# A change to a kernel

A Trainium2 kernel in raw Bass. Each change is traced through the code before it is run; then its result is given, and at the end why.

## The inputs

From the reference program:

~~~python
kernel_name = 'mk_seq_postln_d2_jaxref_r4_8a5948'
~~~

The reference program's inputs, by name, type and shape:

~~~text
L0_attn_x: float32 [4, 1024, 256]
L0_attn_Wq: float32 [256, 256]
L0_attn_Wk: float32 [256, 256]
L0_attn_Wv: float32 [256, 512]
L0_attn_Wg: float32 [256, 512]
L0_attn_Wgk1: float32 [256, 16]
L0_attn_Wgk2: float32 [16, 256]
L0_attn_bgk2: float32 [256]
L0_attn_Wo: float32 [512, 256]
L0_attn_rms_w: float32 [128]
L0_ffn_ln_gamma: float32 [256]
L0_ffn_ln_beta: float32 [256]
L0_ffn_router_w: float32 [8, 256]
L0_ffn_gate_up_w: float32 [8, 1536, 256]
L0_ffn_down_w: float32 [8, 256, 768]
L0_ffn_shared_gate_up_w: float32 [512, 256]
L0_ffn_shared_down_w: float32 [256, 256]
L1_attn_Wq: float32 [512, 256]
L1_attn_bq: float32 [512]
L1_attn_Wk: float32 [512, 256]
L1_attn_bk: float32 [512]
L1_attn_Wv: float32 [256, 256]
L1_attn_bv: float32 [256]
L1_attn_Wo: float32 [256, 256]
L1_attn_bo: float32 [256]
L1_attn_head_norm_w: float32 [16, 16]
L1_attn_lq1: float32 [16, 16]
L1_attn_lk1: float32 [16, 16]
L1_attn_lq2: float32 [16, 16]
L1_attn_lk2: float32 [16, 16]
L1_ffn_Wr: float32 [256, 8]
L1_ffn_Wi: float32 [8, 256, 256]
L1_ffn_Wo: float32 [8, 256, 256]
~~~

## The kernel

This version passes the check below. Parts that the changes do not touch are left out, as marked.

~~~python
from collections import namedtuple
from contextlib import ExitStack
import numpy as np
import concourse.bass as bass
from concourse import mybir
F32 = mybir.dt.float32
BF16 = mybir.dt.bfloat16
F32R = mybir.dt.float32r
I32 = mybir.dt.int32
U32 = mybir.dt.uint32
NT = 71
ALU = mybir.AluOpType
# ... lines 13 to 16 left out
class Step:
    def __init__(self, sem):
        self.sem, self.n = sem, 0
    def on(self, ins):
        ins.then_inc(self.sem, 1)
        self.n += 1
        return self.n
# ... lines 24 to 40 left out
def layernorm_stats(e, step, ST, MV, tiles):
# ... lines 42 to 44 left out
    for i in range(len(tiles)):
        e.wait_ge(step.sem, first + i)
        a = e.bn_aggr(MV[:, i, :], ST[:, i, :])
    return a
def rsqrt(e, step, K, dst, src, tmp, scale, col):
    n = step.on(e.activation(tmp, src, ACT.Ln, bias=K.EPS[:, col:col + 1], scale=scale))
    e.wait_ge(step.sem, n)
    return e.activation(dst, tmp, ACT.Exp, scale=-0.5)
# ... lines 53 to 58 left out
def gla(nc, A, K, PS, D, own):
    ctx = ExitStack()
    S = GLA(K.banks[0])
# ... lines 62 to 86 left out
    ST8 = sb("S", [128, 2, 2, 4, 128])
# ... lines 88 to 129 left out
    def pool(e):
        for d, z in ((XG, 1.0), (QG, 0.0), (KZ, 0.0), (AT, 0.0), (ST8, 0.0), (NALL, 0.0)):
            e.memset(d[:], z).then_inc(S.g_cleared, 1)
        for t in range(9):
            u = t - 1
            if t < 8:
                for h in HALF:
# ... lines 137 to 141 left out
                    e.tensor_tensor(KG[:, h, :].rearrange("p (c s) -> p c s", s=64), KD[:, h, :].rearrange("p (c s) -> p c s", s=64),
                                    lastc, ALU.mult).then_inc(S.kg, 1)
                for b in QUAD:
# ... lines 145 to 147 left out
                    e.tensor_tensor(SG[:, b, :], SG[:, b, :], RMS[:], ALU.mult).then_inc(S.sg, 1)
            if t > 0:
# ... lines 150 to 153 left out
                e.wait_ge(own.pool.sem, n)
                e.tensor_tensor(nav[:, :, u, :], nav[:, :, u, :], BET[:].unsqueeze(1).to_broadcast([128, 4, 256]), ALU.add).then_inc(S.nr, 1)
    def act(e):
        def explog():
            e.preload_act_table_set("natural_log_exp_and_others")
        for t in range(9):
            u = t - 1
            bank = turned[t]
            if t == 0:
                e.wait_ge(S.g_xt0, 16)
                e.activation(XTH[:], XTS[0][:], ACT.Copy).then_inc(S.xhi, 1)
                e.wait_ge(S.g_ld_w, 64)
                for n in "qkvg":
                    e.activation(WH[n][0][:], raw[n], ACT.Copy).then_inc(S.whi, 1)
            if t < 8:
# ... lines 169 to 173 left out
                e.activation(XG[0:16, :], PS[0:16, bank[0], :], ACT.Copy).then_inc(S.xg, 1)
                explog()
                for p in HALF:
                    kb, c = bank[5 + p], slice(512 * p, 512 * p + 512)
# ... lines 178 to 183 left out
                    e.wait_ge(own.act.sem, n)
                    n = own.act.on(e.activation(GE[:, c], GA[:, c], ACT.Exp, scale=-1.0))
                    e.wait_ge(own.act.sem, n)
                    e.activation(GA[:, c], GE[:, c], ACT.Ln, bias=K.EPS[:, 2:3]).then_inc(S.ga, 1)
                for b in QUAD:
# ... lines 189 to 191 left out
                    e.activation(V[:, b, :], PS[:, bank[(7, 0, 5, 6)[b]], :], ACT.Copy).then_inc(S.vv, 1)
            if t > 0:
                for b in QUAD:
# ... lines 195 to 199 left out
                    e.activation(YT[:, 4 * b:4 * b + 4, :], PS[:, bank[(7, 0, 5, 6)[b]], :].rearrange("p (h s) -> p h s", h=4), ACT.Copy).then_inc(S.yt, 1)
            if t < 8:
                for h in HALF:
                    kb = bank[(7, 0)[h]]
# ... lines 204 to 207 left out
                    e.activation(EP[:, h, :], PS[:, kb, :], ACT.Exp).then_inc(S.ep, 1)
                    if t > 0:
                        e.wait_ge(S.kd, 2 * t)
                    e.activation(EM[:, h, :], PS[:, kb, :], ACT.Exp, scale=-1.0).then_inc(S.em, 1)
# ... lines 212 to 225 left out
            if t < 8:
# ... lines 227 to 232 left out
                if t < 7:
                    e.wait_ge(xt_ld[(t + 1) % 2], nth(t + 1))
                    e.wait_ge(S.pe_g, 4 * t + 4)
                    e.activation(XTH[:], XTS[(t + 1) % 2][:], ACT.Copy).then_inc(S.xhi, 1)
# ... lines 237 to 239 left out
            if t < 8:
                for b in QUAD:
                    for hd in QUAD:
# ... lines 243 to 245 left out
                        if b + hd:
                            e.wait_ge(own.act.sem, n)
                        n = own.act.on(e.activation(SQ[:], PS[:, bank[(3, 4, 7, 0)[b]], 128 * hd:128 * hd + 128], ACT.Square, accum_out=SS[:, 4 * b + hd:4 * b + hd + 1]))
                e.wait_ge(own.act.sem, n)
                rsqrt(e, own.act, K, SR[:], SS[:], SL[:], 1.0 / 128, 0).then_inc(S.sr, 1)
    def dve(e):
        ln_free = [0]
        for t in range(9):
# ... lines 254 to 262 left out
            if t < 8:
# ... lines 264 to 270 left out
                for h in HALF:
# ... lines 272 to 287 left out
                    e.tensor_tensor(KD[:, h, :], PS[:, bank[3 + h], :], EM[:, h, :], ALU.mult).then_inc(S.kd, 1)
# ... lines 289 to 296 left out
            if t < 8:
                for h in HALF:
                    for p in HALF:
# ... lines 300 to 310 left out
                        a.then_inc(S.at, 1)
            if t > 0:
# ... lines 313 to 315 left out
                e.wait_ge(own.dve.sem, n)
# ... lines 317 to 331 left out
            if t < 8:
                for c in HALF:
                    if c == 1 and t > 0:
                        turn_out()
                    for h in HALF:
                        for b in QUAD:
# ... lines 338 to 344 left out
                            e.scalar_tensor_tensor(out=ST8[:, 1 - c, h, b, :], in0=ST8[:, c, h, b, :], scalar=ecol,
                                                   in1=PS[:, bank[5 + h], 128 * b:128 * b + 128], op0=ALU.mult, op1=ALU.add).then_inc(S.ss, 1)
# ... lines 347 to 361 left out
    def pe(e):
# ... lines 363 to 365 left out
        for t in range(9):
# ... lines 367 to 442 left out
            if t < 8:
# ... lines 444 to 460 left out
                for b in QUAD:
# ... lines 462 to 468 left out
                    else:
                        e.wait_ge(S.at, 4 * t + b - 1)
# ... lines 471 to 473 left out
                for b in QUAD:
                    e.wait_ge(S.at, 4 * t + 4)
# ... lines 476 to 492 left out
            if t < 8:
                for c in HALF:
                    if c == 1 and t > 0:
                        turn_out()
                    for h in HALF:
# ... lines 498 to 502 left out
                        for b in QUAD:
                            for hh in HALF:
                                hd = 2 * h + hh
# ... lines 506 to 508 left out
                    for b in QUAD:
                        for h in HALF:
# ... lines 511 to 514 left out
                            for hh in HALF:
                                hd = 2 * h + hh
# ... lines 517 to 536 left out
class Vector:
    def __init__(self, e, step):
        self.e, self.step, self.n = e, step, 0
    def wait(self):
        if self.n:
            self.e.wait_ge(self.step.sem, self.n)
    def put(self, ins):
        self.n = self.step.on(ins)
# ... lines 545 to 551 left out
UP8 = lambda m: m.unsqueeze(2).to_broadcast([128, 32, 8])
# ... lines 553 to 555 left out
def choose_after(v, K, C):
    b3 = [128, 32, 8]
    def top(m, oh, r):
        v.red(m[:], C.PB[:], ALU.max)
        v.tt(C.T8[:], C.PB[:], UP8(m[:]), ALU.is_equal)
        v.tt(C.T8[:], C.T8[:], K.IREV[:].unsqueeze(1).to_broadcast(b3), ALU.mult)
# ... lines 562 to 565 left out
    v.put(v.e.reciprocal(C.R1[:], C.M2[:]))
    v.tt(C.PB[:], C.PB[:], UP8(C.R1[:]), ALU.mult)
    top(C.M1, C.OH, C.R1)
    v.wait()
    v.put(v.e.scalar_tensor_tensor(out=C.PB[:], in0=C.OH[:], scalar=-2.0, in1=C.PB[:], op0=ALU.mult, op1=ALU.add))
    top(C.M2, C.LG, C.R1)
def choice(sb, tag):
    t = [sb(n + tag, [128, 32, 8]) for n in ("LG", "PB", "OH", "T8")] + [sb(n + tag, [128, 32]) for n in ("M1", "M2", "R1")]
    return namedtuple("Choice", "LG PB OH T8 M1 M2 R1")(*t)
# ... lines 575 to 577 left out
def moe(nc, A, K, PS, D, own, before):
    ctx = ExitStack()
    S = MOE(K.banks[1])
    sb = lambda n, s, d=F32: ctx.enter_context(nc.sbuf_tensor(n, s, d))
# ... lines 582 to 584 left out
    WALL = sb("WALL", [128, 8 * 4608])
# ... lines 586 to 602 left out
    at = lambda c, n, k: WALL[:, 7 * 4608 + c:7 * 4608 + c + n].rearrange("p (k n) -> p k n", k=k)
    SGU, SNT, SDN, SHS, XR0 = at(0, 1024, 2), at(1024, 1024, 2), at(2048, 512, 2), at(2560, 1024, 2), at(3584, 1024, 4)
# ... lines 605 to 610 left out
    ctx.close()
    def sp(e):
# ... lines 613 to 617 left out
        def expert(x, c0=0, c1=4608):
            e.dma_start(WALL[:, 4608 * x + c0:4608 * x + c1], A["we"][x][:, c0:c1]).then_inc(S.m_ld_we, 16)
# ... lines 620 to 657 left out
    def pool(e):
# ... lines 659 to 664 left out
        clear(e, K, K.banks[0], 1)
    def act(e):
        leave(e, K, before)
        def turned(t):
            for k in HALF:
# ... lines 670 to 672 left out
                e.activation(SNT[:, k, :], PS[:, k, :], ACT.Copy).then_inc(S.snt, 1)
# ... lines 674 to 691 left out
        for s in range(NT + 1):
            if s > 0:
# ... lines 694 to 697 left out
                e.activation(HB[:, 768:1536], PS[:, b0:b0 + 2, :].rearrange("p k s -> p (k s)")[:, 0:768], ACT.Copy).then_inc(S.ht, 1)
# ... lines 699 to 704 left out
    def dve(e):
        leave(e, K, before)
        v = Vector(e, own.dve)
        def hidden(t):
            for f in HALF:
# ... lines 710 to 713 left out
                e.tensor_tensor(SHS[:, f, :], PS[:, 3 + 2 * f, :], SU, ALU.mult).then_inc(S.shs, 1)
        def added(t):
            for p in HALF:
                kb = (7, 0)[p] if t == 0 else 6 + p
                e.wait_ge(S.pe_sdn, 2 * t + p + 1)
                e.wait_ge(xr_ld[t % 2], nth(t))
                e.tensor_tensor(XR[t % 2][:, 2 * p:2 * p + 2, :], XR[t % 2][:, 2 * p:2 * p + 2, :],
                                PS[:, kb, :].rearrange("p (b d) -> p b d", b=2), ALU.add).then_inc(S.sxa, 1)
# ... lines 722 to 728 left out
        e.tensor_tensor(CC, C.OH[:], C.LG[:], ALU.add).then_inc(S.chosen, 1)
# ... lines 730 to 736 left out
        for x in range(8):
            n = own.dve.on(e.tensor_tensor_scan(INC[:, :, x], ONE[:, 0:32], TOT[:, :, x], 0.0, ALU.mult, ALU.add))
# ... lines 739 to 741 left out
        v.put(e.tensor_tensor(C32, INC[:, 31, :].unsqueeze(2).to_broadcast([128, 8, 32]), CNT[:, 0:32].unsqueeze(1).to_broadcast([128, 8, 32]), ALU.is_gt))
        v.red(TL[:], C32, ALU.add)
        v.wait()
        v.put(e.tensor_tensor_scan(IT[:], ONE[:, 0:8], TL[:], 0.0, ALU.mult, ALU.add))
# ... lines 746 to 750 left out
        v.put(e.scalar_tensor_tensor(out=POS, in0=BT[:].unsqueeze(1).to_broadcast([128, 32, 8]), scalar=128.0, in1=POS, op0=ALU.mult, op1=ALU.add))
        for k, oh in enumerate((C.OH, C.LG)):
            v.tt(C.T8[:], oh[:], POS, ALU.mult)
# ... lines 754 to 757 left out
        v.tt(CT, IT[:].unsqueeze(1).to_broadcast([128, 72, 8]), CNT[:, 32:104].unsqueeze(2).to_broadcast([128, 72, 8]), ALU.is_le)
        v.red(TE[:], CT, ALU.add)
        v.wait()
        v.put(e.tensor_scalar(TE[:], TE[:], 7.0, 4608.0, ALU.min, ALU.mult))
# ... lines 762 to 766 left out
        v.put(e.reciprocal(GT[0][:], GT[1][:]))
        v.tt(GT[1][:], C.R1[:], GT[0][:], ALU.mult)
# ... lines 769 to 779 left out
        for s in range(NT + 1):
            if s < NT:
# ... lines 782 to 787 left out
                e.tensor_tensor(HI, gu[:, 768:1536], SI[:], ALU.mult).then_inc(S.hh, 1)
# ... lines 789 to 795 left out
    def pe(e):
# ... lines 797 to 799 left out
        def turn(t):
            for k in HALF:
                if t > 0:
                    e.wait_ge(S.snt, 2 * t - 1 + k)
                if t == 2 and k == 0:
                    e.wait_ge(S.sxa, 2)
                for b in QUAD:
                    a = e.transpose(PS[:, k, 128 * b:128 * b + 128], nav[:, b, t, 128 * k:128 * k + 128], idn[:])
                a.then_inc(S.pe_snt, 1)
# ... lines 809 to 820 left out
        def down(t):
            e.wait_ge(S.shs, 2 * t + 2)
            for p in HALF:
                kb = (7, 0)[p] if t == 0 else 6 + p
                if t == 0 and p == 1:
                    e.wait_ge(S.snt, 3)
                elif t == 1:
# ... lines 828 to 831 left out
                elif t > 1:
                    e.wait_ge(S.sxa, 2 * t - 1 + p)
                for j in HALF:
                    b = 2 * p + j
                    for f in HALF:
                        a = e.matmul(PS[:, kb, 256 * j:256 * j + 256], SHS[:, f, 128 * b:128 * b + 128], SDN[:, f, :], start=f == 0, stop=f == 1)
                a.then_inc(S.pe_sdn, 1)
        turn(0)
        up(0)
        turn(1)
# ... lines 842 to 848 left out
        for t in range(1, 8):
            if t < 7:
                turn(t + 1)
# ... lines 852 to 854 left out
        def turn_rows(s):
# ... lines 856 to 858 left out
            elif s == 0:
# ... lines 860 to 908 left out
def feed(n):
    if n < 6:
        g, i = 0, n
    else:
        g, i = (n - 6) // 7 + 1, (n - 6) % 7
        if g == 8:
            return "turn", 7, 0
        if i == 2:
            return "turn", g - 1, 0
        i -= i > 2
    return ("sum", g, i) if i < 4 else (("root", "norm")[i - 4], g, 0)
def rope(nc, A, K, PS, D, own, before):
    ctx = ExitStack()
    S = ROPE(K.banks[0])
    sb = lambda n, s, d=F32: ctx.enter_context(nc.sbuf_tensor(n, s, d))
# ... lines 924 to 949 left out
    ctx.close()
    def sp(e):
# ... lines 952 to 973 left out
        for i in range(32):
# ... lines 975 to 978 left out
            if i % 4 == 3:
                b, q = i // 8, i // 4 % 2
                e.wait_ge(S.r_val, i // 2 + 1)
                e.dma_start(D.VP[b][:, 4 * q:4 * q + 4, :], VS[q][:]).then_inc(vs_st[q], 16)
        store(31)
    def pool(e):
# ... lines 985 to 995 left out
        clear(e, K, K.banks[1], 2)
# ... lines 997 to 1007 left out
    def act(e):
        leave(e, K, before)
        def bring(n):
            what, g, _ = feed(n)
# ... lines 1012 to 1014 left out
            if what == "turn":
                c = slice(512 * g, 512 * g + 512)
                for k in HALF:
                    e.wait_ge(S.pe_rx, 2 * g + k + 1)
                    e.activation(XH[:, k, c], PS[:, 6 + k, :], ACT.Copy).then_inc(S.r_xhi, 1)
        def high(i):
# ... lines 1021 to 1023 left out
            e.activation(PP[i % NP][:, 0, :, :], TT[i % NP][:, 0:2, :], ACT.Copy).then_inc(S.r_hi, 1)
# ... lines 1025 to 1028 left out
        for i in HALF:
            e.activation(SQW[i], WW[i], ACT.Square).then_inc(S.r_sqw, 1)
            n = own.act.on(e.activation(BQK[i], BQK[i], ACT.Abs))
        e.wait_ge(own.act.sem, n)
        e.sem_inc(S.r_ab, 1)
        for i in HALF:
            e.activation(WWH[i][:], WW[i], ACT.Copy).then_inc(S.r_wwhi, 1)
        e.wait_ge(S.r_mxw, 4)
        n = own.act.on(e.activation(RW[:], MW[:], ACT.Ln, scale=256.0))
        e.wait_ge(own.act.sem, n)
        e.activation(RW[:], RW[:], ACT.Exp, scale=0.5).then_inc(S.r_rtw, 1)
# ... lines 1040 to 1043 left out
        e.activation(CS[1][:], CS[0][:], ACT.Copy, scale=CQ[:, 1:2]).then_inc(S.r_cs, 1)
        e.wait_ge(S.r_cs, 1)
        e.activation(CS[0][:], CS[0][:], ACT.Copy, scale=CQ[:, 0:1]).then_inc(S.r_cs, 1)
        e.activation(WVH[:], WV1[:], ACT.Copy).then_inc(S.r_vhi, 1)
# ... lines 1048 to 1053 left out
    def dve(e):
        leave(e, K, before)
        def bring(n):
            what, g, i = feed(n)
            xs = [X[:, 4 * g + j, :] for j in range(4)]
            if what == "sum":
                t = 4 * g + i
                for k in HALF:
# ... lines 1062 to 1070 left out
                    e.scalar_tensor_tensor(out=X[:, t, :], in0=YG[z][:], scalar=GT[k][:, t:t + 1],
                                           in1=(XL[g % 2][:, i, :], X[:, t, :])[k], op0=ALU.mult, op1=ALU.add).then_inc(S.r_cmb, 1)
# ... lines 1073 to 1078 left out
            if what == "turn":
# ... lines 1080 to 1101 left out
        n = own.dve.on(e.scalar_tensor_tensor(out=BD[:], in0=RW[:], scalar=1e-15, in1=MB[:], op0=ALU.add, op1=ALU.add))
        e.wait_ge(own.dve.sem, n)
        n = own.dve.on(e.reciprocal(CQ[:], BD[:]))
        e.scalar_tensor_tensor(out=K.SCL[:], in0=BD[:, 0:1], scalar=0.25 * 2.0 / LARGEST / LARGEST, in1=BD[:, 1:2], op0=ALU.mult, op1=ALU.mult)
        e.wait_ge(own.dve.sem, n)
        e.tensor_scalar(CQ[:], CQ[:], LARGEST / 2.0 ** 0.5, None, ALU.mult).then_inc(S.r_cq, 1)
# ... lines 1108 to 1115 left out
        for i in range(32):
            b, qi, c, hf = place(i)
            ka = 2 * (i % 3)
            for h in HALF:
                for o, f in ((0, h), (1, 1 - h)):
# ... lines 1121 to 1124 left out
                    a = e.scalar_tensor_tensor(out=TT[i % NP][:, 2 * o + h, :], in0=PS[:, ka + o, :], scalar=BB[:, qi, 2 * c + o:2 * c + o + 1],
                                               in1=CS[qi][:, f, 512 * hf:512 * hf + 512], op0=ALU.add, op1=ALU.mult)
# ... lines 1127 to 1131 left out
            if i % 4 == 3:
                j = i // 4
                for h in HALF:
# ... lines 1135 to 1139 left out
                    e.tensor_tensor(
                        VS[hf][:, 2 * h:2 * h + 2, 0:272].rearrange("p i (h d) -> p i h d", d=17)[:, :, :, 0:16],
                        PS[:, 6 + h, :].rearrange("p (i h d) -> p i h d", i=2, d=16),
                        BV[:].rearrange("p (h d) -> p h d", d=16).unsqueeze(1).to_broadcast([128, 2, 16, 16]), ALU.add).then_inc(S.r_val, 1)
        low(31)
    def pe(e):
        leave(e, K, before)
        idn = K.IDN
        def bring(n):
            what, g, _ = feed(n)
            if what == "turn":
                for k in HALF:
# ... lines 1152 to 1154 left out
                    elif g > 1:
# ... lines 1156 to 1167 left out
        for i in range(32):
# ... lines 1169 to 1184 left out
            if i % 4 == 3:
                j = i // 4
                for h in HALF:
# ... lines 1188 to 1190 left out
                    elif j == 5:
# ... lines 1192 to 1199 left out
                    a.then_inc(S.pe_val, 1)
    def done(e):
        e.wait_ge(K.cleared, 2)
        e.wait_ge(S.r_lo, 32)
        e.wait_ge(S.r_val, 16)
        for z in range(NP):
            e.wait_ge(pp_st[z], 16 * ((32 - z + NP - 1) // NP))
        for s in vs_st:
# ... lines 1208 to 1214 stand in the diff
def attention(nc, A, K, PS, D, own, before, keep):
    ctx = ExitStack()
    S = ATT(K.banks[1])
    s4 = lambda n, s, d=F32: keep.enter_context(nc.sbuf_tensor(n, s, d))
    sb = lambda n, s, d=F32: ctx.enter_context(nc.sbuf_tensor(n, s, d))
    X = K.X
    NE = 4
    IDB, MR = s4("IDB", [128, 128], BF16), s4("MR", [128, 128], BF16)
    WO1 = s4("WO1", [128, 2, 256])
    BO, HN = s4("BO", [128, 256]), s4("HN", [128, 2])
    L1, L2, NL = s4("L1", [128, 16]), s4("L2", [128, 16]), s4("NL", [128, 16])
    NM = [s4(f"NM{i}", [128, 2, 2, 2, 8]) for i in range(2)]
    MP = [s4(f"MP{i}", [32, 2, 128], F16) for i in range(2)]
# ... lines 1228 to 1234 stand in the diff
    KS = [sb(f"KS{i}", [128, 2, 1024], F16) for i in range(4)]
    VP = [sb(f"VP{i}", [128, 8, 288]) for i in range(2)]
    E = sb("E", [128, NE, 4, 512])
    LQ = OB[:].rearrange("p i d -> p (i d)").rearrange("p (a d) -> p a d", d=256)
    OTT = OB[:].rearrange("p i d -> p (i d)").rearrange("p (k s) -> p k s", k=2)
    li = 0.8 - 0.6 * 1.0
    ctx.close()
    qk_ld = (S.a_qk0, S.a_qk1, S.a_qk2, S.a_qk3)
    row_ld = (S.a_row0, S.a_row1, S.a_row2, S.a_row3)
    vp_ld = (S.a_vp0, S.a_vp1)
# ... lines 1245 to 1249 left out
    unit_of = dict(zip(slots, range(19)))
    NU = len(units)
    blocks = [(p, kt) for p in HALF for kt in range(4 * p + 4)]
    def tail(w):
        return (w - 9) // 8 if w >= 9 and w % 8 == 1 else None
    turns = {}
    order = []
    def turn(key, sem, value):
        n = len(order)
        turns[key] = (2 * (n % 2), order[n - 2] if n > 1 else None)
        order.append((sem, value))
    for w in range(-2, 32):
        for s in range(24):
            if w + 2 < 32 and s in unit_of:
                turn(("max", w + 2, s), S.mx, NU * (w + 2) + unit_of[s] + 1)
# ... lines 1265 to 1271 stand in the diff
                    for k in HALF:
                        turn(("join", b, k), S.pj, 2 * b + k + 1)
                if s in (8, 13):
                    q = s // 13
# ... lines 1276 to 1282 stand in the diff
        turn(("out", 3, q), S.op, 7 + q)
    pairs_free = order[-2:]
    pv = lambda k: PS[:, k:k + 2, :]
    flat2 = lambda k: pv(k).rearrange("p k s -> p (k s)")
    singles = (4, 5, 6)
    def span(m):
        p, kt = blocks[m % 12]
        q0 = max(128 * kt, 512 * p)
        return p, kt, q0, 512 * p + 512 - q0
    def sp(e):
        before.done(e)
        e.dma_start(E[:, 0, 0, 0:128], A["c_mrc"]).then_inc(S.a_ld_m, 16)
# ... lines 1295 to 1298 left out
        def fetch(v):
            b, g = v // 8, v % 8
            if v > 3:
                e.wait_ge(S.pe_av, 12 * (v - 3))
# ... lines 1303 to 1308 left out
        def put_rows(v):
            e.wait_ge(S.mlow, v + 1)
# ... lines 1311 to 1314 left out
        def values(b):
            if b > 1:
                e.wait_ge(S.pe_av, 96 * (b - 1))
            e.dma_start(VP[b % 2][:], D.VP[b]).then_inc(vp_ld[b % 2], 16)
# ... lines 1319 to 1330 left out
    def pool(e):
        before.done(e)
        for i in (1, 3):
            for x in HALF:
                e.memset(KS[i][64 * x + 32:64 * x + 64], MAXUNIT).then_inc(S.ones_k, 1)
        e.wait_ge(S.ones_k, 8)
        e.wait_ge(S.a_ld_w, 48)
        for b in QUAD:
# ... lines 1339 to 1344 stand in the diff
            e.tensor_tensor(OA[b % 2][:, :, 32 * g:32 * g + 32].rearrange("p i (h d) -> p i h d", d=16), O1[:], O2[:], ALU.add).then_inc(S.oa, 1)
        def square(b, i):
            e.wait_ge(S.oa, 8 * b + 8)
            if b > 0:
                e.wait_ge(S.pe_op, 2 * b)
            else:
                e.wait_ge(S.lam2, 2)
            e.tensor_tensor(OB[:, i, :], OA[b % 2][:, i, :], OA[b % 2][:, i, :], ALU.mult).then_inc(S.sq1, 1)
        def scale(b, i):
            oh = OA[b % 2][:].rearrange("p i (h d) -> p (i h) d", d=16)
            e.wait_ge(S.rt, b + 1)
            e.tensor_tensor(oh[:, 16 * i:16 * i + 16, :], oh[:, 16 * i:16 * i + 16, :],
                            MS[:, 16 * i:16 * i + 16].unsqueeze(2).to_broadcast([128, 16, 16]), ALU.mult).then_inc(S.osc1, 1)
        for w in range(32):
            for s in range(24):
                m = 12 * w + s // 2
                p, kt, q0, n = span(m)
                if s % 2 and q0 == 128 * kt:
# ... lines 1363 to 1377 stand in the diff
        for i in (0, 2, 4, 6):
            scale(3, i)
    def roots(e, b):
        e.wait_ge(S.ms, b + 1)
        rsqrt(e, own.act, K, MS[:], MS[:], ML[:], 1.0 / 16, 1).then_inc(S.rt, 1)
    def join_out(e, b):
        for k in HALF:
            kb, _ = turns["join", b, k]
            e.wait_ge(S.pe_pj, 2 * b + k + 1)
            e.wait_ge(S.ms, b + 1)
            e.activation(OTT[:, k, :], flat2(kb), ACT.Copy).then_inc(S.pj, 1)
    def root4(e, b, q):
        e.wait_ge(S.mv4, 2 * b + q + 1)
        rsqrt(e, own.act, K, K.RS[:, 0:4], K.MV[:, 0:4, 1], K.LV[:, 0:4], 1.0, 0).then_inc(S.rs4, 1)
    def act(e):
        before.done(e)
        e.preload_act_table_set("natural_log_exp_and_others")
        e.activation(IDB[:], K.IDN[:], ACT.Copy).then_inc(S.idb, 1)
        e.wait_ge(S.a_ld_m, 16)
        e.activation(MR[:], E[:, 0, 0, 0:128], ACT.Copy).then_inc(S.mr, 1)
        for i, (d, s) in enumerate(((L1, S.lam1), (L2, S.lam2))):
            e.wait_ge(s, (1, 2)[i])
            e.activation(d[:], d[:], ACT.Exp).then_inc(S.lamx, 1)
        def put_rows(v):
            kb, _ = turns["rows", v]
            e.wait_ge(S.pe_nm, v + 1)
            if v > 1:
                e.wait_ge(row_ld[v % 4 - 2], 64 * ((v - 2) // 4 + 1))
            e.activation(MP[v % 2][:, 0, :], PS[0:32, kb, 0:128], ACT.Copy, scale=-1.0 / MAXUNIT).then_inc(S.mhi, 1)
        for w in range(-2, 32):
            for s in range(24):
                if w >= 0:
                    m = 12 * w + s // 2
                    p, kt, q0, n = span(m)
                    for x in HALF:
                        i = 48 * w + 2 * s + x
                        e.wait_ge(S.pe_sc, i + 1)
                        if m >= NE:
                            e.wait_ge(S.pe_av, m - NE + 1)
                        elif i == 0:
                            e.wait_ge(S.mr, 1)
                        e.activation(E[:, m % NE, 2 * (s % 2) + x, 0:n], PS[:, singles[i % 3], 0:n], ACT.Exp, scale=K.SCL[:]).then_inc(S.ex, 1)
                    if s == 11:
                        e.wait_ge(S.pe_av, 12 * w + 4)
# ... lines 1422 to 1430 stand in the diff
                    if s == 5:
                        join_out(e, b)
                    if s in (10, 15):
# ... lines 1434 to 1454 stand in the diff
            e.wait_ge(S.sq2, 4)
        e.tensor_reduce(MS[:], OB[:].rearrange("p i (h d) -> p (i h) d", d=16), AX, ALU.add).then_inc(S.ms, 1)
    def out_add(e, b, q):
        kb, _ = turns["out", b, q]
        t0 = 8 * b + 4 * q
        e.wait_ge(S.pe_op, 2 * b + q + 1)
        e.wait_ge(S.bo, b + 1)
        e.tensor_tensor(X[:, t0:t0 + 4, :], X[:, t0:t0 + 4, :], pv(kb).rearrange("p k (i d) -> p (k i) d", i=2), ALU.add).then_inc(S.op, 1)
        e.wait_ge(S.op, 2 * b + q + 1)
        layernorm_stats(e, own.dve, K.ST, K.MV, [X[:, t0 + i, :] for i in range(4)]).then_inc(S.mv4, 1)
    def norm_x(e, b, q):
        xs = [X[:, 8 * b + 4 * q + i, :] for i in range(4)]
        e.wait_ge(S.rs4, 2 * b + q + 1)
        layernorm_apply(e, K, xs, xs)[-1].then_inc(S.xd, 1)
    def dve(e):
# ... lines 1470 to 1474 left out
        n = own.dve.on(e.tensor_tensor(LQ[:, 0, :], LQ[:, 0, :], LQ[:, 1, :], ALU.mult))
        e.tensor_tensor(LQ[:, 2, :], LQ[:, 2, :], LQ[:, 3, :], ALU.mult).then_inc(S.lam2, 1)
        e.wait_ge(own.dve.sem, n)
# ... lines 1478 to 1481 left out
        n = own.dve.on(e.scalar_tensor_tensor(out=NL[:], in0=L2[:], scalar=-li, in1=L1[:], op0=ALU.add, op1=ALU.subtract))
        e.wait_ge(own.dve.sem, n)
        e.wait_ge(S.a_ld_w, 48)
        for k in HALF:
            e.tensor_scalar(WO1[:, k, :], WO1[:, k, :], HN[:, k:k + 1], 1.0 - li, ALU.mult, ALU.mult).then_inc(S.hnw, 1)
        def maximum(v, s):
            u = unit_of[s]
            parts = units[u]
            i, y, c0, n = parts[0]
            kb, _ = turns["max", v, s]
            nm = NM[v % 2][:, int(i > 3 and c0 == 0)]
            e.wait_ge(S.pe_mx, NU * v + u + 1)
            if v > 1 and u == 0:
                e.wait_ge(S.pe_nm, v - 1)
            both = nm.rearrange("p x y i -> p (x y) i")
            if len(parts) == 1:
                src, dst = pv(kb)[:, :, 0:n], nm[:, :, y, i]
            elif len(parts) == 2:
                src, dst = flat2(kb).rearrange("p (j s) -> p j s", j=4), both[:, :, i]
            else:
                src, dst = flat2(kb).rearrange("p (j t s) -> p j t s", j=4, t=2), both[:, :, 0:8:4]
            e.tensor_reduce(dst, src, AX, ALU.max).then_inc(S.mx, 1)
        def put_rows(v):
            kb, _ = turns["rows", v]
            e.wait_ge(S.mhi, v + 1)
            e.scalar_tensor_tensor(out=MP[v % 2][:, 1, :], in0=PS[0:32, kb, 0:128], scalar=-1.0 / MAXUNIT, in1=MP[v % 2][:, 0, :],
                                   op0=ALU.mult, op1=ALU.subtract).then_inc(S.mlow, 1)
        def combine(v):
# ... lines 1510 to 1533 stand in the diff
                    if s in (8, 13):
                        out_add(e, b, s // 13)
                    if s in (12, 17):
# ... lines 1537 to 1544 stand in the diff
        e.wait_ge(S.ot0, v + 1)
        e.wait_ge(S.ot1, v + 1)
        for i in range(8):
            a = e.transpose(PS[:, kb + i // 4, 128 * (i % 4):128 * (i % 4) + 128], OT[:, 128 * i:128 * i + 128], K.IDN[:])
        a.then_inc(S.pe_hd, 1)
    def pe_join(e, b):
        for k in HALF:
            kb, free = turns["join", b, k]
            e.wait_ge(*free)
            e.wait_ge(S.osc1, 8 * b + (8 if b < 3 else 4))
            if b == 3:
                e.wait_ge(S.osc2, 4)
            for i in range(8):
                a = e.transpose(PS[:, kb + i // 4, 128 * (i % 4):128 * (i % 4) + 128], OA[b % 2][:, i, 128 * k:128 * k + 128], K.IDN[:])
            a.then_inc(S.pe_pj, 1)
    def pe_out(e, b, q):
        kb, free = turns["out", b, q]
        e.wait_ge(*free)
        e.wait_ge(S.pj, 2 * b + 2)
        e.wait_ge(S.hnw, 2)
        for i in QUAD:
            t = 4 * q + i
            o = PS[:, kb + i // 2, 256 * (i % 2):256 * (i % 2) + 256]
            for k in HALF:
                a = e.matmul(o, OTT[:, k, 128 * t:128 * t + 128], WO1[:, k, :], start=k == 0, stop=k == 1)
# ... lines 1570 to 1594 stand in the diff
            q, k = QS[v % 4], KS[v % 4]
            if free:
                e.wait_ge(*free)
            e.wait_ge(qk_ld[v % 4], 128 * (v // 4 + 1))
            for z, (i, y, c0, n) in enumerate(parts):
                for x in HALF:
                    r = slice(64 * x, 64 * x + 48)
                    a = e.matmul(PS[:, kb + x, n * z:n * z + n], q[r, y, 128 * i:128 * i + 128], k[r, y, c0:c0 + n], start=True, stop=True, skip_group_check=True)
            if c0 + n < 128 * (i + 1):
                a.then_inc(S.pe_mx, 1)
        def masks(v, s):
            parts = units[unit_of[s]]
            kb, _ = turns["max", v, s]
            i, y, c0, n = parts[0]
            if c0 + n < 128 * (i + 1):
                return
            if v == 0 and unit_of[s] < 9:
                e.wait_ge(S.idb, 1)
                e.wait_ge(S.mr, 1)
            for x in HALF:
                o = PS[:, kb + x, 0:n * len(parts)].rearrange("p (z s) -> p z s", s=n)[:, :, n - 128:n]
                a = e.matmul(o, IDB[:], MR[:].unsqueeze(1).to_broadcast([128, len(parts), 128]), start=False, stop=True, skip_group_check=True)
            a.then_inc(S.pe_mx, 1)
        def put_rows(v):
            kb, free = turns["rows", v]
            e.wait_ge(*free)
            e.wait_ge(S.mxc, v + 1)
            e.transpose(PS[0:32, kb, 0:128], NM[v % 2][:, 0].rearrange("p x y i -> p (x y i)"), K.IDN[:]).then_inc(S.pe_nm, 1)
        for w in range(-2, 32):
            for s in range(24):
                if w >= 0:
                    m = 12 * w + s // 2
                    p, kt, q0, n = span(m)
                    y = s % 2
                    for x in HALF:
                        i = 48 * w + 2 * s + x
                        r = slice(64 * x, 64 * x + 50)
                        if i > 2:
                            e.wait_ge(S.ex, i - 2)
                        e.wait_ge(row_ld[w % 4], 64 * (w // 4 + 1))
                        if i == 0:
                            e.wait_ge(S.ones_k, 8)
                        e.matmul(PS[:, singles[i % 3], 0:n], KS[w % 4][r, y, 128 * kt:128 * kt + 128], QS[w % 4][r, y, q0:q0 + n],
# ... lines 1638 to 1650 stand in the diff
                    pe_heads(e, w - 1)
                if tail(w) is not None:
                    b = tail(w)
                    if s == 5:
                        pe_join(e, b)
                    if s in (8, 13):
                        pe_out(e, b, s // 13)
# ... lines 1658 to 1664 stand in the diff
    return stage, namedtuple("Parts", parts)(**parts)
MIX = group("""x_ld_w x_ld_r x_st0 x_st1 pe_tx tx zhi zlo pe_jn chi clo pe_lg2 lgs2 probs2 wts1 wts2 comb pe_y yadd mv5 rs5 yn""")
def mix(nc, A, K, PS, D, own, out, at, keep):
    S = MIX(K.banks[2])
    T = at.S
    X, OA, OB = K.X, at.OA, at.OB
    sb = lambda n, s, d=F32: keep.enter_context(nc.sbuf_tensor(n, s, d))
    RW2 = sb("RW2", [128, 2, 8])
# ... lines 1673 to 1688 left out
    for i, (what, n, k) in enumerate(kinds):
# ... lines 1690 to 1693 left out
    def free_of(key):
        bank, i = uses[key]
        return kinds[i - 3] if i > 2 else (T.ex, 32 * 48 - 2 + i)
    def sp(e):
        e.wait_ge(T.pe_av, 384)
# ... lines 1699 to 1707 left out
    def act(e):
        def turned(n, k):
            bank, _ = uses["x", n, k]
# ... lines 1711 to 1713 left out
            if k == 0:
# ... lines 1715 to 1717 left out
                else:
                    e.wait_ge(T.pe_pj, 6)
            e.activation(xf[:, k, :], PS[:, bank, :], ACT.Copy).then_inc(S.tx, 1)
            if k == 1:
                e.wait_ge(S.tx, 2 * n + 2)
                e.activation(ZH[:, :, c], xf, ACT.Copy).then_inc(S.zhi, 1)
        def join(x):
            bank, _ = uses["join", x, 0]
            e.wait_ge(S.pe_jn, x + 1)
            e.activation(CH[:, :, x, :], PS[:, bank, :].rearrange("p (m o) -> p m o", m=2), ACT.Copy).then_inc(S.chi, 1)
        for n in range(6):
            turned(n, 0)
            turned(n, 1)
            if n == 3:
                at.roots(e, 3)
# ... lines 1733 to 1735 left out
        at.join_out(e, 3)
        at.root4(e, 3, 0)
        at.root4(e, 3, 1)
# ... lines 1739 to 1746 left out
    def dve(e):
# ... lines 1748 to 1752 left out
        def join(x):
            bank, _ = uses["join", x, 0]
            e.wait_ge(S.chi, x + 1)
            e.tensor_tensor(CL[:, :, x, :], PS[:, bank, :].rearrange("p (m o) -> p m o", m=2), CH[:, :, x, :].bitcast(F32), ALU.subtract).then_inc(S.clo, 1)
        def square(i):
            e.wait_ge(T.oa, 32)
            e.wait_ge(T.pe_op, 6)
            e.tensor_tensor(OB[:, i, :], OA[1][:, i, :], OA[1][:, i, :], ALU.mult).then_inc(T.sq2, 1)
        def scale(i):
            oh = OA[1][:].rearrange("p i (h d) -> p (i h) d", d=16)
            e.wait_ge(T.rt, 4)
            e.tensor_tensor(oh[:, 16 * i:16 * i + 16, :], oh[:, 16 * i:16 * i + 16, :],
                            at.MS[:, 16 * i:16 * i + 16].unsqueeze(2).to_broadcast([128, 16, 16]), ALU.mult).then_inc(T.osc2, 1)
        for n in range(6):
            turned(n)
            join(n)
            if n in (1, 2):
                square(4 * n - 3)
                square(4 * n - 1)
                if n == 2:
                    at.means(e, 3)
            if n in (4, 5):
                scale(4 * n - 15)
                scale(4 * n - 13)
        join(6)
        join(7)
        at.out_add(e, 3, 0)
        at.norm_x(e, 3, 0)
        at.out_add(e, 3, 1)
        at.norm_x(e, 3, 1)
# ... lines 1783 to 1790 left out
        v.tt(C.OH[:], C.OH[:], UP8(C.M1[:]), ALU.mult)
        v.tt(C.LG[:], C.LG[:], UP8(C.M2[:]), ALU.mult)
        v.tt(COMB[:], C.OH[:], C.LG[:], ALU.add)
        v.wait()
        for n in range(8):
            for i in QUAD:
                t = 4 * n + i
                for ep in QUAD:
                    g = 16 * n + 4 * i + ep
                    e.wait_ge(S.pe_y, g + 1)
                    for j in HALF:
                        if 2 * ep + j:
                            v.wait()
                        a = e.scalar_tensor_tensor(out=X[:, t, :], in0=PS[:, g % 7, 256 * j:256 * j + 256], scalar=COMB[:, t, 2 * ep + j:2 * ep + j + 1],
                                                   in1=X[:, t, :], op0=ALU.mult, op1=ALU.add)
# ... lines 1806 to 1814 left out
            else:
                e.wait_ge(T.pe_op, 8)
            layernorm_apply(e, K, xs, [YO[n % 2][:, i, :] for i in range(4)])[-1].then_inc(S.yn, 1)
    def pe(e):
        idn = K.IDN
        def turned(n, k):
            bank, _ = uses["x", n, k]
            e.wait_ge(*free_of(("x", n, k)))
            e.wait_ge(T.xd, n + 1)
# ... lines 1824 to 1826 left out
        def join(x):
            bank, _ = uses["join", x, 0]
# ... lines 1829 to 1834 left out
        def logits(n):
            e.wait_ge(S.tx, 2 * n + 2)
            if n == 0:
                e.wait_ge(T.ot1, 32)
                e.wait_ge(S.x_ld_r, 16)
            for i in QUAD:
                for k in HALF:
                    a = e.matmul(pl[:, 4 * n + i, :], XF[n % 2][:, k, 128 * i:128 * i + 128], RW2[:, k, :], start=k == 0, stop=k == 1)
            a.then_inc(S.pe_lg2, 1)
        for n in range(6):
# ... lines 1845 to 1852 stand in the diff
        at.pe_join(e, 3)
        at.pe_out(e, 3, 0)
        at.pe_out(e, 3, 1)
        for n in (6, 7):
            turned(n, 0)
            turned(n, 1)
        for n in (6, 7):
            logits(n)
        for n in range(8):
            for i in QUAD:
                ts = slice(128 * (4 * n + i), 128 * (4 * n + i) + 128)
                for ep in QUAD:
                    g = 16 * n + 4 * i + ep
                    if g == 0:
                        for s, val in (*at.pairs_free, *last_free):
# ... lines 1868 to 1875 left out
                    a.then_inc(S.pe_y, 1)
    return namedtuple("Stage", "pe dve act pool sp")(pe, dve, act, lambda e: None, sp)
def program(nc, A, out):
    with ExitStack() as ctx:
        PS = ctx.enter_context(nc.psum_tensor("PS", [128, 8, 512], F32))
        sb = lambda n, s, d=F32, c=ctx: c.enter_context(nc.sbuf_tensor(n, s, d))
        small = dict(IDN=sb("IDN", [128, 128]), EPS=sb("EPS", [128, 4]), ST=sb("ST", [128, 4, 6]), MV=sb("MV", [128, 4, 2]),
                     LV=sb("LV", [128, 4]), RS=sb("RS", [128, 4]), IREV=sb("IREV", [128, 8]), SCL=sb("SCL", [128, 1]),
# ... lines 1884 to 1890 stand in the diff
        dram = lambda n, s, d=F32: nc.dram_tensor(n, s, d, kind="Internal").ap()
        D = dict(XS=dram("xs_sorted", (128 * NT, 256)), YS=dram("ys_sorted", (128 * NT, 256)), XR=dram("x_resid", (128, 32, 256)),
                 PARTS=dram("parts", (2, 4, 2, 4, 128, 1024), F16), VP=dram("values", (4, 128, 8, 288)))
        D = namedtuple("Dram", D)(**D)
        own = {n: Step(ctx.enter_context(nc.semaphore(f"own_{n}"))) for n in ("dve", "act", "pool")}
        own = namedtuple("Own", own)(**own)
        st_gla = gla(nc, A, K, PS, D, own)
        st_moe = moe(nc, A, K, PS, D, own, st_gla)
# ... lines 1899 to 1905 left out
        with nc.Block() as block:
            @block.sync
            def _(e):
# ... lines 1909 to 1911 left out
            def _(e):
# ... lines 1913 to 1915 left out
            def _(e):
# ... lines 1917 to 1919 left out
            def _(e):
# ... lines 1921 to 1923 left out
            def _(e):
# ... lines 1925 to 1991 left out
~~~

## The check

Each version is built for the chip and then run in the instruction-level simulator with its race detector on. The run must end, and the outputs must be finite and agree with the reference within bounds. A version can fail by a data race, a semaphore race, a deadlock, NaN or inf, wrong values, a read of memory that it has not written, or a refusal by the build. The simulator fills memory that was never written with NaN and refuses most reads of bytes that still belong to an earlier tile. The race detector takes semaphore waits and drains, with what follows from them, as order. Queue order serves between TensorE's matmuls and transposes, except in the row-tile case below; on another engine it does not order a compute instruction's write after an earlier compute instruction's read, whatever the distance. It also counts as data races, when nothing orders them, two engines on one PSUM bank and 32-partition quadrant, reads included; two matmuls from different row tiles of one tiling mode into one bank and quadrant; and two Pool instructions in which different Q7 cores both read or both write the same 16 partitions, the cores being counted from each operand's start partition. A wait on an engine's compute instruction covers its earlier compute instructions. Most reads of SBUF or PSUM bytes last written under another tensor's name are refused, padding included.

## Change 1, to the kernel above

~~~diff
--- before.py
+++ after.py
@@ -1208,7 +1208,7 @@
             e.wait_ge(s, 64)
     return namedtuple("Stage", "pe dve act pool sp done")(pe, dve, act, pool, sp, done)
 ATT = group("""a_ld_m a_ld_w a_ld_lq a_qk0 a_qk1 a_qk2 a_qk3 a_row0 a_row1 a_row2 a_row3 a_vp0 a_vp1
-    pe_mx mx mxc pe_nm mhi mlow pe_sc ex sel pe_av ot0 ot1 pe_hd hd oa sq1 sq2 ms rt osc1 osc2 pe_pj pj pe_op op mv4 rs4 xd
+    pe_mx mx mxc pe_nm mhi mlow pe_sc ex sel pe_av ot0 ot1 pe_hd ohs rcp nlr hd oa sq1 sq2 ms rt osc1 osc2 pe_pj pj pe_op op mv4 rs4 xd
     ones_k lam1 lam2 lamx nlam hnw bo idb mr""")
 LAG = 2
 MAXUNIT = 2.0 ** 15
@@ -1228,7 +1228,8 @@
     OT = s4("OT", [128, 1024])
     OA = [s4(f"OA{i}", [128, 8, 256]) for i in range(2)]
     OB = s4("OB", [128, 8, 256])
-    RC = s4("RC", [128, 8, 4])
+    RC = s4("RC", [128, 8, 2, 2])
+    OH = [s4(f"OH{i}", [128, 8, 2, 2, 17]) for i in range(2)]
     O1, O2 = s4("O1", [128, 8, 2, 16]), s4("O2", [128, 8, 2, 16])
     MS, ML = s4("MS", [128, 128]), s4("ML", [128, 128])
     QS = [sb(f"QS{i}", [128, 2, 1024], F16) for i in range(4)]
@@ -1265,7 +1266,7 @@
             if w >= 1 and s == 2 and w + 1 < 32:
                 turn(("rows", w + 1), S.mlow, w + 2)
             if w >= 1 and s == 6:
-                turn(("heads", w - 1), S.hd, w)
+                turn(("heads", w - 1), S.ohs, w)
             if tail(w) is not None:
                 b = tail(w)
                 if s == 5:
@@ -1276,7 +1277,7 @@
                     turn(("out", b, q), S.op, 2 * b + q + 1)
         if w < 0:
             turn(("rows", w + 2), S.mlow, w + 3)
-    turn(("heads", 31), S.hd, 32)
+    turn(("heads", 31), S.ohs, 32)
     for k in HALF:
         turn(("join", 3, k), S.pj, 7 + k)
     for q in HALF:
@@ -1339,6 +1340,15 @@
             e.tensor_tensor(X[:, 8 * b:8 * b + 8, :], X[:, 8 * b:8 * b + 8, :], BO[:].unsqueeze(1).to_broadcast([128, 8, 256]), ALU.add).then_inc(S.bo, 1)
         def add_heads(v):
             b, g = v // 8, v % 8
+            b4 = [128, 8, 2, 16]
+            o = OH[v % 2]
+            e.wait_ge(S.rcp, v + 1)
+            e.tensor_tensor(RC[:, :, :, 1], RC[:, :, :, 1], NL[:, 2 * g:2 * g + 2].unsqueeze(1).to_broadcast([128, 8, 2]), ALU.mult).then_inc(S.nlr, 1)
+            if v > 0:
+                e.wait_ge(S.oa, v)
+            e.tensor_tensor(O1[:], o[:, :, :, 0, 0:16], RC[:, :, :, 0].unsqueeze(3).to_broadcast(b4), ALU.mult)
+            e.wait_ge(S.nlr, v + 1)
+            e.tensor_tensor(O2[:], o[:, :, :, 1, 0:16], RC[:, :, :, 1].unsqueeze(3).to_broadcast(b4), ALU.mult).then_inc(S.hd, 1)
             e.wait_ge(S.hd, v + 1)
             if b > 1 and g == 0:
                 e.wait_ge(S.pe_pj, 2 * (b - 1))
@@ -1363,15 +1373,14 @@
                     e.wait_ge(S.ex, 4 * m + 4)
                     e.affine_select(out=E[:, m % NE, :, 0:128], in_=E[:, m % NE, :, 0:128], pattern=[[0, 4], [1, 128]],
                                     compare_op=ALU.is_ge, fill=0.0, base=0, channel_multiplier=-1).then_inc(S.sel, 1)
-                if w >= 1 and s == 6:
+                if w >= 1 and s == 10:
                     add_heads(w - 1)
                 if w >= 8 and w % 8 == 0:
-                    if 7 <= s < 15:
-                        square(w // 8 - 1, s - 7)
-                    if s >= 20:
-                        scale(w // 8 - 1, s - 20)
+                    if 11 <= s < 19:
+                        square(w // 8 - 1, s - 11)
                 if tail(w) is not None and s < 4:
-                    scale(tail(w), 4 + s)
+                    scale(tail(w), 2 * s)
+                    scale(tail(w), 2 * s + 1)
         add_heads(31)
         for i in (0, 2, 4, 6):
             square(3, i)
@@ -1422,9 +1431,13 @@
                         if w > 0:
                             e.wait_ge(S.pe_hd, w)
                         e.activation(OT[:, 0:512], PS[:, 7, :], ACT.Copy).then_inc(S.ot0, 1)
-                if w >= 1 and s == 2 and w + 1 < 32:
+                if w >= 1 and s == 3:
+                    second_half(e, w - 1)
+                if w >= 1 and s == 8:
+                    take_heads(e, w - 1)
+                if w >= 1 and s == 4 and w + 1 < 32:
                     put_rows(w + 1)
-                if w >= 8 and w % 8 == 0 and s == 18:
+                if w >= 8 and w % 8 == 0 and s == 22:
                     roots(e, w // 8 - 1)
                 if tail(w) is not None:
                     b = tail(w)
@@ -1434,21 +1447,24 @@
                         root4(e, b, s // 15)
             if w < 0:
                 put_rows(w + 2)
-    def heads(e, v):
-        g = v % 8
+        second_half(e, 31)
+        take_heads(e, 31)
+    def second_half(e, w):
+        e.wait_ge(S.pe_av, 12 * w + 12)
+        if w > 0:
+            e.wait_ge(S.pe_hd, w)
+        e.activation(OT[:, 512:1024], PS[:, 7, :], ACT.Copy).then_inc(S.ot1, 1)
+    def take_heads(e, v):
         kb, _ = turns["heads", v]
-        ov = flat2(kb).rearrange("p (i h m d) -> p i h m d", i=8, h=2, m=2)
-        rc4 = RC[:].rearrange("p i (h m) -> p i h m", m=2)
-        b4 = [128, 8, 2, 16]
         e.wait_ge(S.pe_hd, v + 1)
-        n = own.dve.on(e.reciprocal(rc4, ov[:, :, :, :, 16]))
-        e.wait_ge(own.dve.sem, n)
-        n = own.dve.on(e.tensor_tensor(rc4[:, :, :, 1], rc4[:, :, :, 1], NL[:, 2 * g:2 * g + 2].unsqueeze(1).to_broadcast([128, 8, 2]), ALU.mult))
-        e.wait_ge(own.dve.sem, n)
+        if v > 1:
+            e.wait_ge(S.hd, v - 1)
+        e.activation(OH[v % 2][:].rearrange("p i h m d -> p (i h m) d"), flat2(kb).rearrange("p (j d) -> p j d", d=32)[:, :, 0:17], ACT.Copy).then_inc(S.ohs, 1)
+    def denominators(e, v):
+        e.wait_ge(S.ohs, v + 1)
         if v > 0:
-            e.wait_ge(S.oa, v)
-        e.tensor_tensor(O1[:], ov[:, :, :, 0, 0:16], rc4[:, :, :, 0].unsqueeze(3).to_broadcast(b4), ALU.mult)
-        e.tensor_tensor(O2[:], ov[:, :, :, 1, 0:16], rc4[:, :, :, 1].unsqueeze(3).to_broadcast(b4), ALU.mult).then_inc(S.hd, 1)
+            e.wait_ge(S.hd, v)
+        e.reciprocal(RC[:], OH[v % 2][:, :, :, :, 16]).then_inc(S.rcp, 1)
     def means(e, b):
         e.wait_ge(S.sq1, 8 * b + (8 if b < 3 else 4))
         if b == 3:
@@ -1510,24 +1526,17 @@
             nm = NM[v % 2][:].rearrange("p c x y i -> p c (x y) i")
             e.wait_ge(S.mx, NU * v + NU)
             e.tensor_tensor(nm[:, 0, :, 4:8], nm[:, 0, :, 4:8], nm[:, 1, :, 4:8], ALU.max).then_inc(S.mxc, 1)
-        def second_half(w):
-            e.wait_ge(S.pe_av, 12 * w + 12)
-            if w > 0:
-                e.wait_ge(S.pe_hd, w)
-            e.tensor_copy(OT[:, 512:1024], PS[:, 7, :]).then_inc(S.ot1, 1)
         for w in range(-2, 32):
             for s in range(24):
-                if w >= 1 and s == 3:
-                    second_half(w - 1)
                 if w + 2 < 32 and s in unit_of:
                     maximum(w + 2, s)
                     if unit_of[s] == NU - 1:
                         combine(w + 2)
                 if w >= 1 and s == 2 and w + 1 < 32:
                     put_rows(w + 1)
-                if w >= 1 and s == 6:
-                    heads(e, w - 1)
-                if w >= 8 and w % 8 == 0 and s == 16:
+                if w >= 1 and s == 9:
+                    denominators(e, w - 1)
+                if w >= 8 and w % 8 == 0 and s == 20:
                     means(e, w // 8 - 1)
                 if tail(w) is not None:
                     b = tail(w)
@@ -1537,8 +1546,7 @@
                         norm_x(e, b, s // 17)
             if w < 0:
                 put_rows(w + 2)
-        second_half(31)
-        heads(e, 31)
+        denominators(e, 31)
     def pe_heads(e, v):
         kb, free = turns["heads", v]
         e.wait_ge(*free)
@@ -1570,25 +1578,30 @@
         a.then_inc(S.pe_op, 1)
     def pe(e):
         before.done(e)
-        def products(m):
+        def products(m, half):
             w = m // 12
             b, g = w // 8, w % 8
             p, kt, q0, n = span(m)
-            if kt == 0:
-                if p == 1:
-                    e.wait_ge(S.ot0, w + 1)
-                elif w > 0:
-                    e.wait_ge(S.ot1, w)
-            if q0 == 128 * kt:
-                e.wait_ge(S.sel, 8 * w + kt + 1)
-            else:
-                e.wait_ge(S.ex, 4 * m + 4)
-            e.wait_ge(vp_ld[b % 2], 16 * (b // 2 + 1))
+            if half == 0:
+                if kt == 0:
+                    if p == 1:
+                        e.wait_ge(S.ot0, w + 1)
+                    elif w > 0:
+                        e.wait_ge(S.ot1, w)
+                if q0 == 128 * kt:
+                    e.wait_ge(S.sel, 8 * w + kt + 1)
+                else:
+                    e.wait_ge(S.ex, 4 * m + 4)
+                e.wait_ge(vp_ld[b % 2], 16 * (b // 2 + 1))
+            elif n <= 256:
+                return
+            c0, c1 = (256 * half, min(n, 256 * half + 256))
             for jj in QUAD:
                 hd = 2 * g + jj // 2
-                a = e.matmul(PS[32 * jj:32 * jj + 32, 7, 512 - n:512], VP[b % 2][:, kt, 17 * hd:17 * hd + 32],
-                             E[:, m % NE, jj, 0:n], start=kt == 0, stop=True, skip_group_check=True)
-            a.then_inc(S.pe_av, 1)
+                a = e.matmul(PS[32 * jj:32 * jj + 32, 7, 512 - n + c0:512 - n + c1], VP[b % 2][:, kt, 17 * hd:17 * hd + 32],
+                             E[:, m % NE, jj, c0:c1], start=kt == 0 and half == 0, stop=True, skip_group_check=True)
+            if c1 == n:
+                a.then_inc(S.pe_av, 1)
         def maximum(v, s):
             parts = units[unit_of[s]]
             kb, free = turns["max", v, s]
@@ -1638,13 +1651,9 @@
                                  start=True, stop=True).then_inc(S.pe_sc, 1)
                 if w + 2 < 32 and s in unit_of:
                     maximum(w + 2, s)
-                if s % 2:
-                    if w + 2 < 32:
-                        for z in (s - 1, s):
-                            if z in unit_of:
-                                masks(w + 2, z)
-                    if w >= 0 and m >= LAG:
-                        products(m - LAG)
+                    masks(w + 2, s)
+                if w >= 0 and m >= LAG:
+                    products(m - LAG, s % 2)
                 if w >= 1 and s == 2 and w + 1 < 32:
                     put_rows(w + 1)
                 if w >= 1 and s == 6:
@@ -1658,7 +1667,9 @@
             if w < 0:
                 put_rows(w + 2)
         for m in range(384 - LAG, 384):
-            products(m)
+            products(m, 0)
+            products(m, 1)
+        pe_heads(e, 31)
     stage = namedtuple("Stage", "pe dve act pool sp")(pe, dve, act, pool, sp)
     parts = dict(S=S, OA=OA, OB=OB, MS=MS, turns=turns, pairs_free=pairs_free, roots=roots, join_out=join_out, root4=root4, means=means, out_add=out_add,
                  norm_x=norm_x, pe_heads=pe_heads, pe_join=pe_join, pe_out=pe_out)
@@ -1845,8 +1856,6 @@
             turned(n, 0)
             turned(n, 1)
             join(n)
-            if n == 0:
-                at.pe_heads(e, 31)
             logits(n)
         join(6)
         join(7)
@@ -1884,7 +1893,7 @@
                      GT=[sb(f"GT{i}", [128, 32]) for i in range(2)], PI=[sb(f"PI{i}", [128, 32], U32) for i in range(2)])
         first = ExitStack()
         small.update(NALL=sb("NALL", [128, 32, 256], F32, first), LGA=sb("LGA", [128, 32, 8], F32, first), X=None,
-                     banks=[[ctx.enter_context(nc.semaphore(f"s{i}_{j}")) for j in range(n)] for i, n in enumerate((57, 51, 22))],
+                     banks=[[ctx.enter_context(nc.semaphore(f"s{i}_{j}")) for j in range(n)] for i, n in enumerate((57, 53, 22))],
                      left=ctx.enter_context(nc.semaphore("left")), cleared=ctx.enter_context(nc.semaphore("cleared")),
                      scattered=ctx.enter_context(nc.semaphore("scattered")), fetched=[ctx.enter_context(nc.semaphore(f"fetched{i}")) for i in range(2 * AHEAD + 2)])
         K = namedtuple("Kept", small)(**small)
~~~

### Trace

1. Hunks in order.
- ATT gains `ohs rcp nlr`.
- `RC` becomes [128,8,2,2]; new `OH[0..1]`, [128,8,2,2,17] fp32, in `keep`.
- The "heads" turn is released by `S.ohs` instead of `S.hd` (two hunks).
- Pool `add_heads` takes over the `NL` product and `O1`, `O2`, reading `OH`, `RC`.
- Pool schedule: `add_heads` s=10, `square` s=11..18, all `scale` in the tail window, s=0..3.
- Act schedule: `second_half` s=3, `put_rows` s=4, `take_heads` s=8, `roots` s=22; new `second_half`, `take_heads` (Act), `denominators` (DVE).
- DVE loses `second_half` and `heads`; `denominators` s=9, `means` s=20.
- PE `products` splits into column halves in bank 7; `masks` follows `maximum` at once; `pe_heads(e, 31)` moves from `mix` into attention.
- `banks[1]` goes from 51 to 53.

2. Semaphore count: three names are added, the bank grows by two. The old ATT list holds 13 + 27 + 9 = 49 names, the new one 52. The bank is shared with MOE, whose list is left out. 52 ≤ 53 fits.

3. Space: `OH` adds 2 × 544 × 4 = 4352 bytes per partition. The total cannot be formed, since allocations are left out. `RC` stays 128 bytes.

4. Operands. Pool now reads `OH`, `RC`, `NL`, all SBUF, all from partition 0 over 128 partitions, so each Q7 core keeps its own 16. `take_heads` reads `flat2(kb)` as [128,32,32] cut to 0:17, and writes `OH` as (i h m) = 32 by 17. The old view had d = 1024/32 = 32, the same layout. `denominators(v)` waits `S.ohs` ≥ v+1 before the first read of `OH`; Pool follows through `S.rcp`.

5. `RC` and `OH` hazards.
- `reciprocal(v)` overwrites `RC` after `S.hd` ≥ v, the `O2` of v−1, which covers `O1` and the `nlr` product on Pool.
- `take_heads(v)` overwrites `OH[v % 2]` after `S.hd` ≥ v−1, the `O2` of v−2; the DVE read of v−2 precedes it through `rcp`.
- The `nlr` product writes `RC[..., 1]` while `O1` reads `RC[..., 0]`: interleaved but disjoint elements. `O2` waits `S.nlr` ≥ v+1.
- `O1`, `O2` are rewritten after `S.oa` ≥ v, the add that read them. The add waits `S.hd` ≥ v+1.
- `NL` is written on DVE. If DVE waits on it before its loop, `rcp` carries the order to Pool.

6. Split `products`. For m=0: kt=0, n=512. Half 0 writes columns 0:256 with `start=True`; half 1 writes 256:512 with `start=False`. The Trainium skill, "PSUM — Partial Sum Buffer", states that a first matmul clears the written-bits of the whole bank on the quadrants it writes, and that a later matmul overwrites where bits are clear. Each jj owns quadrant jj, so half 1 overwrites correctly. m=1: q0=128, n=384, halves 128:384 and 384:512, both accumulate. m=2: n=256, half 0 has c1 == n and increments, half 1 returns. m=3: n=128 likewise. `pe_av` still rises once per m. Between halves, could another `start=True` hit bank 7? Scores use `singles` 4..6, turns use banks 0..3: none does.

7. Deadlock, bank 7 hand-over. At window w, s=4, PE runs `products(12w, 0)`, waiting `S.ot1` ≥ w. Act issues `second_half(w-1)` at s=3, after exp i = 48w+7. It needs `pe_av` ≥ 12w: `products(12w-1)` runs at PE s=2,3, needing `sel` after `ex` ≥ 48w, already given. It needs `pe_hd` ≥ w−1 from the previous window. Exp 48w+7 needs score s=3, x=1, issued before PE s=4. No cycle. Before, `ot1` came from DVE; PE still waits on it, so bank 7 is not shared unordered. `OT` writes stay guarded by `pe_hd`.

8. Act `put_rows(w+1)` at s=4, PE's at s=2, DVE's at s=2 waits `mhi`. DVE stalls at s=2 until Act passes exp s=4, which needs PE score i = 48w+9. Before that score PE runs `maximum` at s=3, if a unit sits there. Its `free` is the turn two back: order is max(s=2), rows, max(s=3), so it waits on max(s=2), reduced by DVE before `put_rows`. A `maximum` at s=4 waits on rows, but is issued after the s=4 scores, so Act reaches `put_rows` first. If no unit sat at s=2 the wait goes further back. `slots` is left out, but a rows wait needs the second turn after rows, at s ≥ 4. Closed. DVE `put_rows` waits `mhi`, so the two PSUM reads are ordered.

9. Heads turn. PE `pe_heads(w-1)` at s=6 waits `ot0`, `ot1` ≥ w, both given by s=3. Act `take_heads` runs after the s=8 exps, needing score 48w+17. The second turn after heads waits `S.ohs` ≥ w. With units at s=7 and s=8, max(s=8) waits, and PE issues it after the s=8 scores, so Act proceeds. In non-tail windows that is the earliest case, since max(s=6) is ordered before heads. In a tail window join(0), join(1) at s=5, then max(6), heads, max(7), max(8): the same. With no unit at 7 the wait falls later, on out(q=0) at s=8 or beyond, also after the scores. `hd` ≥ w−2 comes from Pool a window earlier.

10. Pool chain against `sel`. `add_heads(w-1)` at s=10 waits `rcp`, from DVE s=9, after DVE's max units up to s=9. PE reaches those after `products` at s=8 of block 12w+2, whose `sel` Pool issued at s=5. Free. `square` at s=11..18 waits `oa` ≥ 8b+8 (own s=10) and `pe_op` ≥ 2b, long given. `means` at DVE s=20 needs `sq1` from Pool s=18, behind `sel` at s=17 needing exps of s=17, which precede. `roots` at Act s=22 needs `ms`; DVE s=20 needs PE `maximum` and `masks` up to s=20, which need only earlier Act work. `scale` at tail s=0..3 waits `rt`, given; `pe_join` at s=5 needs `osc1` ≥ 8b+8, which Pool reaches after `sel` at s=3. `MS` is rewritten eight windows later, through `pe_op`.

11. `masks` directly after `maximum`: both on TensorE. The score matmuls use rows 0:48 or 64:112; the mask matmul uses all 128 rows, a different tiling mode, writing the same bank. The stated rule concerns row tiles of one tiling mode; TensorE matmuls complete in program order. At odd s the old order was already adjacent. `pe_mx` now rises strictly in unit order.

12. End. PE: `products(382)`, `products(383)`, then `pe_heads(31)`, waiting `ot1` ≥ 32 from Act `second_half(31)`, which needs `pe_av` ≥ 384 and `pe_hd` ≥ 31. Its `free` is two turns back, already releasable. Act `take_heads(31)` waits `pe_hd` ≥ 32, `hd` ≥ 30. DVE `denominators(31)` waits `hd` ≥ 31 (Pool w=31, s=10); Pool `add_heads(31)` follows. `mix` keeps `T.ot1` ≥ 32 before writing logits.

13. Weighing. No certain fault appears in the printed lines. The riskiest new access is the `start=False` half at kt=0, closed by half 0's `start=kt == 0 and half == 0` clearing the bank quadrant; next is Pool's read of `RC`, closed by `S.rcp` and `S.nlr`. Residual risks: SBUF room for `OH`, the `NL` order, and a range-based view of the interleaved `RC` accesses. A pass is expected.

Verdict before the run: it passes the check (chance of passing: 66 in 100).

### Result

The version passed the check. It also gave the right result on a Trainium2 chip.

## Why change 1 passed

A near version deadlocked:

~~~text
DeadlockException: Deadlock detected!
simulate(): machine quiescent with 35 timeline(s) still parked — deadlock:
  core 0 I-13955: parked on SemWait { wait: SyncWait { sync_type: semaphore, id: 170, ant_name: Some("s1_13"), wait_mode: sem_ge_imm, wait_value: Some(215), wait_reg: None }, receive_overhead_ns: 7 }
  core 0 I-2098: parked on SemWait { wait: SyncWait { sync_type: semaphore, id: 177, ant_name: Some("s1_20"), wait_mode: sem_ge_imm, wait_value: Some(448), wait_reg: None }, receive_overhead_ns: 35 }
[cut]
~~~

From that version to this one:

~~~diff
--- before.py
+++ after.py
@@ -1379,6 +1379,7 @@
                     if 11 <= s < 19:
                         square(w // 8 - 1, s - 11)
-                if tail(w) is not None and s < 8:
-                    scale(tail(w), s)
+                if tail(w) is not None and s < 4:
+                    scale(tail(w), 2 * s)
+                    scale(tail(w), 2 * s + 1)
         add_heads(31)
         for i in (0, 2, 4, 6):
~~~

The risk is a wait cycle between Pool and TensorE in tail windows, a rule that comes from the code. `pe_join` at s == 5 waits `S.osc1` ≥ 8b+8, so all eight `scale` calls must finish before TensorE issues the scores of s=6 and s=7. Pool's loop puts `e.wait_ge(S.ex, 4 * m + 4)` ahead of `scale` at odd s on diagonal blocks, and blocks 0..3 are all diagonal.

With `scale(tail(w), s)` for `s < 8`, the eighth call sits behind the wait at s=7. The first tail window is w=9, so m = 111 and the wait is 4·111+4 = 448. That count needs the s=7 exps, whose scores stand behind `pe_join`.

The message fits. Counted in list order from 0, name 20 of `ATT` is `ex`, so I-2098 (`s1_20`, 448) is likely that Pool wait. Name 13 is `pe_mx`, so I-13955 is likely DVE's `maximum`: 215 = 19·11+5+1 if `NU` is 19.

The passing lines `s < 4`, `scale(tail(w), 2 * s)` and `scale(tail(w), 2 * s + 1)` finish at s=3, behind `S.ex` ≥ 440, which scores issued before `pe_join` supply. The original kernel was protected the same way: its last `scale(tail(w), 4 + s)` came at s=3.

The trace in hindsight. Step 10 decided it: `pe_join` needs `osc1` ≥ 8b+8, "which Pool reaches after `sel` at s=3".

Step 2 is false: "13 + 27 + 9 = 49 names, the new one 52". The lists hold 13 + 28 + 9 = 50 and 53, so the bank of 53 is filled exactly.

Step 9 is false in "`hd` ≥ w−2 comes from Pool a window earlier". It comes from `add_heads(w-3)` in window w−2, two windows earlier.

Step 11 overstates in "At odd s the old order was already adjacent". The old loop `for z in (s - 1, s)` called `masks` for slot s−1 first, so a unit's mask followed its own `maximum` directly only where slot s−1 issued no mask.

Steps 2, 3, 8 and 9 rested on left-out lines (MOE list, allocations, `slots`). The pass settles the room for `OH`, and the checker flagged neither the `NL` read nor the interleaved `RC` accesses.

To carry over. When work is moved between slots of a hand-scheduled raw Bass loop, find the last increment that a consumer's wait needs and list every wait ahead of it on the producer's queue. Check that none of those depends on instructions the consumer's engine issues after its own wait.
